# A change to a kernel

A Trainium2 kernel in raw Bass. Each change is traced through the code before it is run; then its result is given, and at the end why.

## The inputs

From the reference program:

~~~python
kernel_name = 'mk_macaron_d1_jaxref_r4_0318c1'
_drawn_inputs = setup_inputs
def setup_inputs(seed: int=0):
    np.random.seed(seed)
    _w = jnp.asarray
    def _L0_attn_setup():
        import jax, jax.numpy as jnp
        import numpy as np
        NUM_HEADS = 16
        ROPE_BASE = 10000.0
        QK_GAIN_INIT = 12.0
        EPS = 1e-06
        ROPE_MASK = jnp.asarray(np.tile([1.0, 0.0], NUM_HEADS // 2), dtype=jnp.float32)
        def _rope_cos_sin(seqlen, head_dim, dtype):
            half = head_dim // 2
            inv_freq = ROPE_BASE ** (-jnp.arange(0, half, dtype=jnp.float32) / half)
            theta = jnp.arange(seqlen, dtype=jnp.float32)[:, None] * inv_freq[None, :]
            return (jnp.cos(theta).astype(dtype), jnp.sin(theta).astype(dtype))
        def _apply_rope(t, cos, sin):
            d2 = t.shape[-1] // 2
            t1, t2 = (t[..., :d2], t[..., d2:])
            c = cos[None, :, None, :]
            s = sin[None, :, None, :]
            return jnp.concatenate([t1 * c - t2 * s, t1 * s + t2 * c], axis=-1)
        def _unit_norm(t):
            return t * jax.lax.rsqrt(jnp.sum(t * t, axis=-1, keepdims=True) + EPS)
        key = jax.random.key(seed)
        k0, k1, k2 = jax.random.split(key, 3)
        B, S, Dm = (2, 512, 512)
        x = jax.random.normal(k0, (B, S, Dm), dtype=jnp.float32)
        w_qkv = jax.random.normal(k1, (Dm, 3 * Dm), dtype=jnp.float32) * Dm ** (-0.5)
        w_out = jax.random.normal(k2, (Dm, Dm), dtype=jnp.float32) * Dm ** (-0.5)
        q_gain = jnp.full((NUM_HEADS,), QK_GAIN_INIT, dtype=jnp.float32)
        return {'x': x, 'w_qkv': w_qkv, 'w_out': w_out, 'q_gain': q_gain}
    _L0_attn_in = _L0_attn_setup()
    def _L0_ffn_setup():
        import jax, jax.numpy as jnp
        import numpy as np
        DIM_IN = 512
        DIM_HIDDEN = 2048
        key = jax.random.key(seed)
        k_x, k_g, k_u, k_d = jax.random.split(key, 4)
        s_in = 1.0 / np.sqrt(DIM_IN)
        s_hid = 1.0 / np.sqrt(DIM_HIDDEN)
        x = jax.random.normal(k_x, (4, 512, DIM_IN), dtype=jnp.float32)
        w_gate = jax.random.uniform(k_g, (DIM_HIDDEN, DIM_IN), jnp.float32, -s_in, s_in)
        w_up = jax.random.uniform(k_u, (DIM_HIDDEN, DIM_IN), jnp.float32, -s_in, s_in)
        w_down = jax.random.uniform(k_d, (DIM_IN, DIM_HIDDEN), jnp.float32, -s_hid, s_hid)
        return {'x': x, 'w_gate': w_gate, 'w_up': w_up, 'w_down': w_down}
    _L0_ffn_in = _L0_ffn_setup()
    _d = {'L0_attn_x': _L0_attn_in['x'], 'L0_attn_w_qkv': _L0_attn_in['w_qkv'], 'L0_attn_w_out': _L0_attn_in['w_out'], 'L0_attn_q_gain': _L0_attn_in['q_gain'], 'L0_ffn_w_gate': _L0_ffn_in['w_gate'], 'L0_ffn_w_up': _L0_ffn_in['w_up'], 'L0_ffn_w_down': _L0_ffn_in['w_down']}
    _x0 = _d['L0_attn_x']
    _d['L0_attn_x'] = jax.random.normal(jax.random.fold_in(jax.random.key(seed), 1), (8, 512, 512), dtype=_x0.dtype)
    del _x0
    return _d
def setup_inputs(seed=0):
    import zlib
    import numpy as np
    out = dict(_drawn_inputs(seed))
    spreads = {'L0_attn_q_gain': (12.0, 0.2)}
    factors = {}
    for name, (base, spread) in spreads.items():
        noise = np.random.default_rng([zlib.crc32(name.encode()), seed]).standard_normal(out[name].shape)
        drawn = base * np.exp(spread * noise) if base else spread * noise
        out[name] = jnp.asarray(drawn.astype(out[name].dtype))
    for name, factor in factors.items():
        out[name] = (out[name] * factor).astype(out[name].dtype)
    return out
~~~

## The kernel

This version passes the check below. Parts that the changes do not touch are left out, as marked.

~~~python
import concourse.bass as bass
from concourse import mybir
from concourse.alu_op_type import AluOpType as ALU
ACT = mybir.ActivationFunctionType
AX_X = mybir.AxisListType.X
RMAX = bass.bass_isa.ReduceOp.max
F32, F16, BF16, I32 = mybir.dt.float32, mybir.dt.float16, mybir.dt.bfloat16, mybir.dt.int32
P = 128
B, S, D, H = 8, 512, 512, 16
HD = D // H
HID = 2048
KC = D // P
TT = S // P
HC = HID // P
HH = H // 2
TH = S // 2
QKV_UNITS = ((0, 2, 3, 3, 2), (1, 2, 3, 3, 2))
GH = 4
ST = 3 * HD
MR = 2 * GH
VW = 2 * HD + 2
YW = 2 * HD + 1
SW = P * TT * (TT + 1) // 2
LN_EPS, QK_EPS = 1e-5, 1e-6
LEAST = 2.0 ** -60
MASKED = -1e36
EXP_BITS = 0x7F800000
LN2 = 0.6931471805599453
def build(nc, x, w_qkv, w_out, q_gain, w_gate, w_up, w_down, rope, out):
    def sb(name, cols, dt):
        return nc.alloc_sbuf_tensor(name, [P, cols], dt)
    WG = sb("WG", 2 * KC * HID, F16)[:, :].rearrange("p (s k n) -> p s k n", s=2, k=KC)
    WU = sb("WU", 2 * KC * HID, F16)[:, :].rearrange("p (s k n) -> p s k n", s=2, k=KC)
    WD = sb("WD", 2 * HC * D, F16)[:, :].rearrange("p (s k n) -> p s k n", s=2, k=HC)
    WQ = sb("WQ", 2 * KC * 3 * D, F16)[:, :].rearrange("p (s k n) -> p s k n", s=2, k=KC)
    WO = sb("WO", 2 * KC * D, F16)[:, :].rearrange("p (s k n) -> p s k n", s=2, k=KC)
    at, place = 0, {}
# ... lines 38 to 43 left out
    def words(name, first=0, n=None):
        a, size = place[name]
        n = size - first if n is None else n
        assert first + n <= size
        return arena[:, a + first:a + first + n]
    def halves(name, first=0, n=None):
        return words(name, first, n).bitcast(F16)
# ... lines 51 to 53 left out
    XT = [halves(n).rearrange("p (s k n) -> p s k n", s=2, k=KC) for n in ("xt", "xt2")]
    YT = [halves(n, 0, 2 * S).rearrange("p (s k n) -> p s k n", s=2, k=2) for n in ("yt", "xt")]
    QT = halves("qt").rearrange("p (h n) -> p h n", h=HH)
    KT = halves("kt").rearrange("p (h n) -> p h n", h=HH)
    V = halves("v").rearrange("p (t h c) -> p t h c", t=TT, h=HH)
    P32 = words("work", 0, SW)
    PHI = halves("work", SW, SW // 2)
    PLO = halves("work", SW + SW // 2, SW // 2)
# ... lines 62 to 66 left out
    STK = halves("work", 5 * D, HH * ST).rearrange("p (h c) -> p h c", h=2 * HH)
    fH = [words("ffn", TH * i, TH) for i in range(2)]
    HP = [[halves("ffn", 2 * TH + TH * q + TH // 2 * i, TH // 2) for q in range(2)] for i in range(2)]
    RAW = [arena[:, 2048 * (i + 1):2048 * (i + 2)].rearrange("p (i d) -> p i d", i=4) for i in range(4)]
    WD32 = arena[:, 2048:2048 + HC * D]
    assert place["v"][0] >= 2048 + HC * D and at - KC * 3 * D >= place["work"][0]
    RAWQ = arena[:, at - KC * 3 * D:at].rearrange("p (k n) -> p k n", k=KC)
    WDflat, WQflat = WD.rearrange("p s k n -> p (s k n)").bitcast(F32), WQ.rearrange("p s k n -> p (s k n)").bitcast(F32)
    RAWD = [WDflat[:, HID * i:HID * (i + 1)] for i in range(4)]
    RAWO = WQflat[:, 0:KC * D]
# ... lines 77 to 106 left out
    mneg = sb("mneg", TT * HH, F32)
    mst = sb("mst", TT * MR, F16)
    yrec = sb("yrec", GH * TT, F32)
    carrier = sb("carrier", 3 * TT, F32)
    lnbias = sb("lnbias", 1, F32)
    psum = nc.alloc_psum_tensor("psum", [P, 8 * 512], F32)
    def ps(b, a=0, n=512):
        return psum[:, b * 512 + a:b * 512 + a + n]
    def ps16(b):
        return psum[:, b * 512:(b + 1) * 512].bitcast(F16)
    def turn_bank(u, t):
        return 2 if t % 2 and u != 2 else 3
    QSEG = {3: 0, 2: 512, 0: 896, 1: 1024}
    KSEG = {0: 0, 1: 512, 3: 896, 2: 1024}
    QBANKS, KBANKS = ((3,), (2, 0), (1,)), ((0,), (1, 3), (2,))
    PCOLS = (slice(0, 512), slice(512, SW))
    names = """c_in raw0 raw1 raw2 raw3 down_in qkv_in out_in c_made wscaled wsent w_tr w_hi w_lo
        dn_tr dn_st gmax_in gmax_all scales wd_hi wd_lo sel_done pro_hi pro_lo dve_pro pool_pro
        x_in0 x_in1 stored0 stored1 x1_done x2_done out_ready var_ready rstd_ready xn_done xt_ps xt_hi xt_lo
        qk_ps v_ps qs_done sq_done vhi_done vlo_done ssq_ready r_ready qn_done rope_done
# ... lines 127 to 129 left out
    s = {n: nc.alloc_semaphore(n) for n in names.split()}
    def per(eng, it, ahead):
        def wait(name, n, k, batch=0):
            eng.wait_ge(s[name], it * n + (ahead + batch) * n + k)
        return wait
    def per_step(wait, fill):
        place_of = {fi: j for j, fi in enumerate(stream(fill))}
        def step(name, f, i, back=0):
            j = place_of[f, i] - back
            if fill is not False:
                wait(name, 2 * STEPS, j + 1 - STEPS)
            elif j >= 0:
                wait(name, 2 * STEPS, j + 1)
        return step
    STEPS = 2 * HC
    AHEAD = 2
    def stream(fill):
        first = [(0, i) for i in range(STEPS)] if fill is not None else []
        second = [(1, i) for i in range(STEPS)] if fill is not False else []
        return second[:AHEAD] + first + second[AHEAD:]
    def ffn_units(steps, j):
        n = len(steps)
        down = [("down",) + steps[j - 2]] if j >= 2 else []
        gate, up = ([[(name,) + steps[j]] for name in ("gate", "up")] if j < n else ([], []))
        units = [gate, up, down] if down and down[0][2] == HC else [down, gate, up]
        if 1 <= j <= n:
            units[0] = units[0] + [("gated",) + steps[j - 1]]
            units[1] = units[1] + [("parts",) + steps[j - 1]]
        if down and down[0][2] % HC == HC - 1:
            units[2] = units[2] + [("residual", down[0][1], down[0][2] // HC)]
        if j >= n:
            units = [sum(units, [])]
        return [u for u in units if u]
    def order(fill):
        o = []
        steps = stream(fill)
        units = [ffn_units(steps, j) for j in range(len(steps) + 2)]
        if fill is None:
            before = {0: [("norm", 3, 2), ("turn", 3, 2), ("norm", 3, 3), ("split", 3, 2)], 1: [("turn", 3, 3), ("split", 3, 3)]}
            for j, point in enumerate(units):
                o += sum(point, []) + before.get(j, [])
            return o
        def point():
            o.extend(sum(units.pop(0), []))
        if fill:
            (g0, u0), (a0, g1, u1), (d0, g2, u2) = (units.pop(0) for _ in range(3))
            o += [("norm", 3, 2), ("stats", 0, 0)] + g0 + [("turn", 3, 2), ("norm", 3, 3), ("stats", 0, 1), ("split", 3, 2)]
            o += u0 + [("turn", 3, 3), ("norm", 0, 0), ("split", 3, 3)] + a0 + g1
            o += [("turn", 0, 0), ("norm", 0, 1), ("split", 0, 0)] + u1
            o += [("turn", 0, 1)] + d0 + [("split", 0, 1)] + g2 + u2
        else:
            o += [("stats", 0, 0), ("stats", 0, 1), ("norm", 0, 0), ("turn", 0, 0), ("norm", 0, 1), ("split", 0, 0),
                  ("turn", 0, 1), ("split", 0, 1)]
            point()
        late = {0: [("stats", 0, 2)], 1: [("norm", 0, 2), ("turn", 0, 2), ("stats", 0, 3)],
                2: [("split", 0, 2), ("norm", 0, 3), ("turn", 0, 3)], 3: [("split", 0, 3)],
                HC + 2: [("stats", 1, 0)], HC + 3: [("norm", 1, 0), ("turn", 1, 0), ("stats", 1, 1)], HC + 4: [("split", 1, 0)],
                HC + 5: [("norm", 1, 1), ("turn", 1, 1)], HC + 6: [("split", 1, 1)]}
        if not fill:
            late.update({4: [("magnitude", 0, 0)], 5: [("magnitude", 0, 1)], 6: [("magnitude", 0, 2)],
                         7: [("magnitude", 0, 3)], 8: [("magnitude", 1, 0)], 10: [("scales", 0, 0)], 12: [("weights", 1, 0)],
                         14: [("weights", 0, 0)], 15: [("weights", 0, 1)], 16: [("weights", 0, 2)], 17: [("weights", 0, 3)]})
        for i in range(STEPS + 2):
            if i:
                point()
            o += late.get(i, [])
        pieces = sum(units, [])
        def some(n=1):
            for _ in range(n):
                if len(pieces) > 1:
                    o.extend(pieces.pop(0))
        some(2)
        o += [("stats", 1, 2), ("stats", 1, 3)]
        some(1)
        for hf in range(2):
            turns = []
            for t in range(TT + 1):
                if t < TT:
                    o.append(("qkv", hf, t))
                o += turns
                turns = []
                if t < TT and not fill:
                    o.append(("qkv out", hf, t))
                if t:
                    o.append(("unit", hf, t - 1))
                if hf == 0 and t == 0:
                    o += [("norm", 1, 2), ("turn", 1, 2), ("norm", 1, 3), ("split", 1, 2)]
                if t < TT and fill:
                    o.append(("qkv out", hf, t))
                elif t == TT:
                    some(2)
                if t == 0:
                    o += [("y turn", 0, 1)] if hf else []
                    some()
                    o += [] if hf else [("turn", 1, 3), ("split", 1, 3)]
                if t:
                    o.append(("stack", hf, t - 1))
                some(QKV_UNITS[hf][t])
                if t:
                    turns = [("stack turn", hf, t - 1), ("stack out", hf, t - 1)]
                if fill or t == TT:
                    o += turns
                    turns = []
            some()
            for h in range(GH):
                o += [("scores max", hf, h), ("row max", hf, h)]
                if h == GH - 1:
                    o.append(("maxima", hf, 0))
                some()
            o.append(("max rows", hf, 0))
            some()
            for h in range(HH):
                o.append(("scores", hf, h))
                if h:
                    o += [("values", hf, h - 1), ("y out", hf, h - 1)]
                o.append(("exp", hf, h))
                some()
                if h == GH + 1:
                    o.append(("y turn", hf, 0))
                if h < GH:
                    some()
                    o += [("scores max", hf, GH + h), ("row max", hf, GH + h)]
                    if h == GH - 1:
                        o.append(("maxima", hf, 1))
                    some()
                else:
                    some()
                if h == GH - 1:
                    o.append(("max rows", hf, 1))
                    some()
            if hf == 0:
                some()
            else:
                o.append(("out part", 0, 0))
            o += [("values", hf, HH - 1), ("y out", hf, HH - 1)]
        o += sum(pieces, [])
        o += [("out part", 0, 1), ("y turn", 1, 1), ("out part", 0, 2), ("out", 0, 0), ("out residual", 0, 0), ("stats", 2, 0),
              ("out", 0, 1), ("out residual", 0, 1), ("norm", 2, 0), ("out", 0, 2), ("stats", 2, 1),
              ("out part", 0, 3), ("turn", 2, 0), ("norm", 2, 1), ("out residual", 0, 2), ("split", 2, 0),
              ("out", 0, 3), ("turn", 2, 1), ("out residual", 0, 3), ("split", 2, 1), ("stats", 2, 2), ("stats", 2, 3)]
        return o
    def run(stages, fill):
        for name, a, b in order(fill):
            if name in stages:
                stages[name](a, b)
    with nc.Block() as block:
        @block.sync
        def _(sp):
            def half_of(batch, th):
                return batch[th * TH:(th + 1) * TH, :].rearrange("(t p) d -> p t d", p=P)
            sp.dma_start(ropev, rope.rearrange("(t p) c -> p t c", p=P)).then_inc(s["c_in"], 16)
            sp.dma_start(gain[:, 0:H], q_gain.rearrange("(a n) -> a n", a=1).broadcast_to([P, H])).then_inc(s["c_in"], 16)
            for j in range(8):
                w = (w_gate if j < 4 else w_up)[(j % 4) * 512:(j % 4 + 1) * 512, :]
                if j >= 4:
                    sp.wait_ge(s["w_tr"], j - 3)
# ... lines 286 to 302 left out
                sp.dma_start(half_of(out[B - 1], th), xb[:, 2 * th:2 * th + 2, :]).then_inc(s[f"stored{th}"], 16)
            for th in range(2):
                sp.wait_ge(s[f"stored{th}"], 16 * B)
        @block.gpsimd
        def _(pool):
            n = [0]
            def link(ins):
                n[0] += 1
                ins.then_inc(s["pool_pro"], 1)
                pool.wait_ge(s["pool_pro"], n[0])
            for m in (ident, ident16, identb, maskq, maskk):
                link(nc.gpsimd.memset(m[:, :], 0.0))
            link(nc.gpsimd.memset(mhalf[:, :], -0.5))
            link(nc.gpsimd.memset(mst[:, :], 0.0))
            link(nc.gpsimd.memset(halves("v"), 1.0))
            for m in (ident, ident16, identb):
                link(nc.gpsimd.affine_select(out=m[:, :], in_=m[:, :], compare_op=ALU.not_equal, fill=1.0,
                                             base=0, pattern=[[-1, P]], channel_multiplier=1))
            link(nc.gpsimd.affine_select(out=maskq[:, :], in_=maskq[:, :], compare_op=ALU.is_ge, fill=MASKED,
                                         base=0, pattern=[[-1, P]], channel_multiplier=1))
            nc.gpsimd.affine_select(out=maskk[:, :], in_=maskk[:, :], compare_op=ALU.is_ge, fill=MASKED,
                                    base=0, pattern=[[1, P]], channel_multiplier=-1).then_inc(s["c_made"], 1)
            pool.wait_ge(s["gmax_in"], 1)
            nc.gpsimd.partition_all_reduce(gall[:, 0:1], gmax[:, 0:1], P, RMAX).then_inc(s["gmax_all"], 1)
            pool.wait_ge(s["wd_lo"], 4)
            kr = KT[ST:ST + MR, :, :]
            link(nc.gpsimd.memset(kr, 4096.0))
            krv = KT[ST:ST + MR, :, :].rearrange("p (a g) n -> p a g n", g=GH)
            link(nc.gpsimd.affine_select(out=krv, in_=krv, compare_op=ALU.is_ge, fill=0.0, base=0,
                                         pattern=[[0, 2], [-2, GH], [0, S]], channel_multiplier=1))
            nc.gpsimd.affine_select(out=krv, in_=krv, compare_op=ALU.is_ge, fill=0.0, base=1,
                                    pattern=[[0, 2], [2, GH], [0, S]], channel_multiplier=-1).then_inc(s["sel_done"], 1)
            pool.wait_ge(s["sel_done"], 1)
            def batch(it, ahead, fill):
                wait = per(pool, it, ahead)
                turns = [0]
                def stats(u, t):
                    wait("var_ready", 12, 4 * u + t + 1)
                    nc.gpsimd.tensor_tensor(rstd[:, t:t + 1], var2[:, t:t + 1], mhalf[:, 0:1], ALU.pow).then_inc(s["rstd_ready"], 1)
                def qkv_out(hf, t):
                    i, c = hf * TT + t, slice(16 * (t % 2), 16 * (t % 2) + 16)
                    wait("ssq_ready", 8, i + 1)
                    nc.gpsimd.tensor_tensor(rn[:, c], ss2[:, c], mhalf[:, :], ALU.pow).then_inc(s["r_ready"], 1)
                def rotate(hf, t):
                    i = hf * TT + t
                    wait("qn_done", 8, i + 1)
                    ev = qn[t % 2].rearrange("p (e o c) -> p e o c", o=2, c=HD)[:, :, 0, :]
                    U = ropeU.rearrange("p (e c) -> p e c", c=HD)
                    W = ropeV.rearrange("p (e c) -> p e c", c=HD)
                    hw = HD // 2
                    def table(a, w):
                        return ropev[:, t, a:a + w].unsqueeze(1).broadcast_to([P, HH, w])
                    nc.gpsimd.tensor_tensor(U, ev, table(0, HD), ALU.mult)
                    nc.gpsimd.tensor_tensor(W[:, :, 0:hw], ev[:, :, hw:HD], table(HD, hw), ALU.mult)
                    turns[0] += 1
                    nc.gpsimd.tensor_tensor(W[:, :, hw:HD], ev[:, :, 0:hw], table(HD + hw, hw), ALU.mult).then_inc(s["pool_chain"], 1)
                    wait("pool_chain", 8, turns[0])
                    nc.gpsimd.tensor_tensor(ev, U, W, ALU.add).then_inc(s["rope_done"], 1)
                def scales(*_):
                    pool.wait_ge(s["gmax_in"], 3)
                    nc.gpsimd.partition_all_reduce(gall[:, 1:3], gmax[:, 1:3], P, RMAX).then_inc(s["gmax_all"], 1)
                run({"stats": stats, "qkv out": qkv_out, "unit": rotate, "scales": scales}, fill)
            batch(0, 0, False)
            with pool.Fori(0, B - 1) as it:
                batch(it, 1, True)
        @block.scalar
        def _(act):
            def scale_rows(j):
                act.wait_ge(s["wsent"], j + 1)
                for i in range(4):
                    c, r = 4 * j + i, RAW[j % 4][:, i, :]
                    ins = nc.scalar.activation(r, r, ACT.Copy, scale=wscale[:, c:c + 1])
                ins.then_inc(s["wscaled"], 1)
            scale_rows(0)
            for j in range(8):
                if j + 1 < 8:
                    scale_rows(j + 1)
                act.wait_ge(s["w_tr"], j + 1)
                W = WG if j < 4 else WU
                for k in range(KC):
                    nc.scalar.activation(W[:, 0, k, (j % 4) * 512:(j % 4 + 1) * 512], ps((j % 2) * 4 + k), ACT.Copy).then_inc(s["w_hi"], 1)
            act.wait_ge(s["scales"], 1)
            for q in range(4):
                nc.scalar.activation(WD[:, 0, 4 * q:4 * q + 4, :], WD32[:, 2048 * q:2048 * (q + 1)].rearrange("p (k n) -> p k n", n=D),
                                     ACT.Copy, scale=gscale[:, 0:1]).then_inc(s["wd_hi"], 1)
            def batch(it, ahead, fill):
                wait = per(act, it, ahead)
                step = per_step(wait, fill)
                def split(u, t):
                    if u < 3:
                        wait("xt_ps", 12, 4 * u + t + 1)
                    else:
                        wait("xt_ps", 12, 8 + t + 1, -1)
                    nc.scalar.activation(XT[u // 2][:, 0, :, t * P:(t + 1) * P], ps(turn_bank(u, t)).rearrange("p (k n) -> p k n", k=KC), ACT.Copy).then_inc(s["xt_hi"], 1)
                def qkv_out(hf, t):
                    i, b2 = hf * TT + t, t % 2
                    wait("qk_ps", 8, i + 1)
                    if t >= 2:
                        wait("st_lo", 8, i - 1)
                    nc.scalar.activation(qn[b2], ps(0), ACT.Square, scale=unscale[:, 1:2]).then_inc(s["sq_done"], 1)
                    nc.scalar.activation(qs[b2], ps(0), ACT.Copy, scale=unscale[:, 1:2]).then_inc(s["qs_done"], 1)
                    wait("v_ps", 8, i + 1)
                    nc.scalar.activation(V[:, t, :, HD:2 * HD], ps(1, 0, 256).rearrange("p (h c) -> p h c", c=HD),
                                         ACT.Copy, scale=2.0 ** -17).then_inc(s["vhi_done"], 1)
                def stack(hf, t):
                    i = hf * TT + t
                    wait("rope_done", 8, i + 1)
                    if t:
                        wait("kt_ps", 8, i)
                    q3 = qn[t % 2].rearrange("p (h c) -> p h c", c=HD)
                    nc.scalar.activation(STK[:, :, 0:HD], q3, ACT.Copy)
                    nc.scalar.activation(STK[:, 0:HH, HD:2 * HD], q3[:, 0:HH, :], ACT.Copy)
                    nc.scalar.activation(STK[:, HH:2 * HH, 2 * HD:ST], q3[:, HH:2 * HH, :], ACT.Copy).then_inc(s["st_hi"], 1)
                def stack_out(hf, t):
                    wait("qt_ps", 8, hf * TT + t + 1)
                    nc.scalar.activation(QT[0:ST, :, t * P:(t + 1) * P], ps16(2)[0:ST, :].rearrange("p (h n) -> p h n", h=HH),
                                         ACT.Copy).then_inc(s["qt_ev"], 1)
                def max_rows(hf, g):
                    wait("mt_ps", 4, hf * 2 + g + 1)
                    nc.scalar.activation(QT[ST:ST + MR, g * GH, :], ps16(3)[ST:ST + MR, 0:S], ACT.Copy).then_inc(s["mt_copied"], 1)
                def exp(hf, h):
                    k = hf * HH + h
# ... lines 425 to 434 left out
                def y_turn(hf, g):
                    k = hf * 2 + g
                    wait("yt_ps", 4, k + 1)
                    nc.scalar.activation(YT[hf][:, 0, g, :], ps(3), ACT.Copy).then_inc(s["yt_hi"], 1)
                def gated(f, i):
                    step("gu_ps", f, i)
                    step("h_lo", f, i, 2)
                    nc.scalar.activation(fH[i % 2], ps(4 + i % 2, 0, TH), ACT.Tanh, scale=tscale[:, i % HC:i % HC + 1]).then_inc(s["tanh_done"], 1)
                def parts(f, i):
                    step("gated", f, i)
                    step("down_done", f, i, 2)
                    nc.scalar.activation(HP[i % 2][0], fH[i % 2], ACT.Copy).then_inc(s["h_hi"], 1)
                def weights(out_, k):
                    if out_:
                        act.wait_ge(s["scales"], 2)
                        nc.scalar.activation(WO[:, 0], RAWO.rearrange("p (k n) -> p k n", k=KC), ACT.Copy, scale=gscale[:, 2:3]).then_inc(s["pro_hi"], 1)
                    else:
                        act.wait_ge(s["pro_lo"], 1)
                        nc.scalar.activation(WQ[:, 0, k], RAWQ[:, k], ACT.Copy, scale=gscale[:, 1:2]).then_inc(s["pro_hi"], 1)
# ... lines 454 to 461 left out
        def _(dve):
            V_ = nc.vector
            n = [0]
            def link(ins):
                n[0] += 1
                ins.then_inc(s["dve_pro"], 1)
                dve.wait_ge(s["dve_pro"], n[0])
            def power_of_two(out, in_):
                link(V_.tensor_scalar(out, in_, LEAST, None, ALU.max))
                link(V_.tensor_scalar(out.bitcast(I32), out.bitcast(I32), EXP_BITS, None, ALU.bitwise_and))
# ... lines 472 to 479 left out
            def w_scales(j):
                c = slice(4 * j, 4 * j + 4)
                dve.wait_ge(s[f"raw{j % 4}"], 16 * (j // 4 + 1))
                link(V_.tensor_reduce(wmax[:, c], RAW[j % 4], AX_X, ALU.max, apply_absolute_value=True))
                power_of_two(wpow[:, c], wmax[:, c])
                link(V_.reciprocal(wrec[:, c], wpow[:, c]))
                V_.tensor_scalar(wscale[:, c], wrec[:, c], 2.0 ** 13, None, ALU.mult).then_inc(s["wsent"], 1)
            w_scales(0)
            w_scales(1)
            for j in range(8):
                if j + 2 < 8:
                    w_scales(j + 2)
                W = WG if j < 4 else WU
# ... lines 493 to 506 left out
            V_.tensor_reduce(gmax[:, 0:1], WD32, AX_X, ALU.max, apply_absolute_value=True).then_inc(s["gmax_in"], 1)
            dve.wait_ge(s["gmax_all"], 1)
            power_of_two(gpow[:, 0:1], gall[:, 0:1])
            link(V_.reciprocal(grec[:, 0:1], gpow[:, 0:1]))
            link(V_.tensor_scalar(unscale[:, 0:1], gpow[:, 0:1], 2.0 ** -14, None, ALU.mult))
            V_.tensor_scalar(gscale[:, 0:1], grec[:, 0:1], 2.0 ** 13, None, ALU.mult).then_inc(s["scales"], 1)
            dve.wait_ge(s["scales"], 1)
            for q in range(4):
                dve.wait_ge(s["wd_hi"], q + 1)
                V_.scalar_tensor_tensor(out=WD[:, 1, 4 * q:4 * q + 4, :].rearrange("p k n -> p (k n)"), in0=WD32[:, 2048 * q:2048 * (q + 1)], scalar=gscale[:, 0:1],
                                        in1=WD[:, 0, 4 * q:4 * q + 4, :].rearrange("p k n -> p (k n)"), op0=ALU.mult, op1=ALU.subtract).then_inc(s["wd_lo"], 1)
            pro_link = link
            LINKS = 3 * TT * 2 + 2 * TT * 2 + 4 + H * 2
            def batch(it, ahead, fill):
                wait = per(dve, it, ahead)
                step = per_step(wait, fill)
                n = [0]
                def link(ins):
                    n[0] += 1
                    ins.then_inc(s["dve_chain"], 1)
                    wait("dve_chain", LINKS, n[0])
                def stats(u, t):
                    src = (xa, xa, xb)[u]
                    if u == 0:
                        wait(f"x_in{t // 2}", 16, 16)
                    else:
                        wait(f"x{u}_done", TT, t + 1)
                    n[0] += 1
                    V_.bn_stats(stat[:, 6 * t:6 * t + 6], src[:, t, :]).then_inc(s["dve_chain"], 1)
                    wait("dve_chain", LINKS, n[0])
                    V_.memset(carrier[:, 4 * u + t:4 * u + t + 1], 0.0)
                    link(V_.bn_aggr(mv[:, 2 * t:2 * t + 2], stat[:, 6 * t:6 * t + 6]))
                    V_.tensor_scalar(var2[:, t:t + 1], mv[:, 2 * t + 1:2 * t + 2], LN_EPS, 2.0 ** -18, ALU.add, ALU.mult).then_inc(s["var_ready"], 1)
                def norm(u, t):
                    src = (xa, xa, xb, xb)[u]
                    k, batch = (4 * u + t, 0) if u < 3 else (8 + t, -1)
                    wait("rstd_ready", 12, k + 1, batch)
                    if k >= 2 or fill is not False:
                        wait("xt_ps", 12, k - 1, batch)
                    if t % 2 and u == 2:
                        wait("s2_ps", 32, 32)
                    V_.tensor_scalar(xn[t % 2], src[:, t, :], mv[:, 2 * t:2 * t + 1], rstd[:, t:t + 1], ALU.subtract, ALU.mult).then_inc(s["xn_done"], 1)
                def split(u, t):
                    if u < 3:
                        wait("xt_hi", 12, 4 * u + t + 1)
                    else:
                        wait("xt_hi", 12, 8 + t + 1, -1)
                    c = slice(t * P, (t + 1) * P)
                    V_.tensor_tensor(XT[u // 2][:, 1, :, c], ps(turn_bank(u, t)).rearrange("p (k n) -> p k n", k=KC), XT[u // 2][:, 0, :, c], ALU.subtract).then_inc(s["xt_lo"], 1)
                def gated(f, i):
                    g, u = ps(4 + i % 2, 0, TH), ps(4 + i % 2, TH, TH)
                    step("tanh_done", f, i)
                    V_.scalar_tensor_tensor(out=fH[i % 2], in0=fH[i % 2], scalar=1.0, in1=g, op0=ALU.add, op1=ALU.mult).then_inc(s["a_done"], 1)
                    step("a_done", f, i)
                    V_.scalar_tensor_tensor(out=fH[i % 2], in0=fH[i % 2], scalar=2.0 ** -50, in1=u, op0=ALU.mult, op1=ALU.mult).then_inc(s["gated"], 1)
                def parts(f, i):
                    step("h_hi", f, i)
                    V_.tensor_tensor(HP[i % 2][1], fH[i % 2], HP[i % 2][0], ALU.subtract).then_inc(s["h_lo"], 1)
                def residual(f, th):
                    step("down_done", f, HC * (th + 1) - 1)
                    dst, name = ((xa, "x1_done"), (xb, "out_ready"))[f]
                    for t in (2 * th, 2 * th + 1):
                        V_.scalar_tensor_tensor(out=dst[:, t, :], in0=ps(6 * f + t % 2), scalar=unscale[:, 0:1], in1=dst[:, t, :],
                                                op0=ALU.mult, op1=ALU.add).then_inc(s[name], 1)
                def qkv_out(hf, t):
                    i, c = hf * TT + t, slice(16 * (t % 2), 16 * (t % 2) + 16)
                    wait("sq_done", 8, i + 1)
                    link(V_.tensor_reduce(ss[:, c], qn[t % 2].rearrange("p (h c) -> p h c", c=HD), AX_X, ALU.add))
                    V_.tensor_scalar(ss2[:, c], ss[:, c], QK_EPS, 2.0 ** -24, ALU.add, ALU.mult).then_inc(s["ssq_ready"], 1)
                    wait("vhi_done", 8, i + 1)
                    V_.scalar_tensor_tensor(out=V[:, t, :, 0:HD], in0=ps(1, 0, 256).rearrange("p (h c) -> p h c", c=HD), scalar=2.0 ** -17,
                                            in1=V[:, t, :, HD:2 * HD], op0=ALU.mult, op1=ALU.subtract).then_inc(s["vlo_done"], 1)
                def unit(hf, t):
                    i, b2 = hf * TT + t, t % 2
                    wait("r_ready", 8, i + 1)
                    wait("qs_done", 8, i + 1)
                    link(V_.tensor_tensor(rn[:, 16 * b2:16 * b2 + HH], rn[:, 16 * b2:16 * b2 + HH], gain[:, 4 * H + hf * HH:4 * H + (hf + 1) * HH], ALU.mult))
                    V_.tensor_tensor(qn[b2].rearrange("p (h c) -> p h c", c=HD), qs[b2].rearrange("p (h c) -> p h c", c=HD),
                                     rn[:, 16 * b2:16 * b2 + 16].unsqueeze(2).broadcast_to([P, 2 * HH, HD]), ALU.mult).then_inc(s["qn_done"], 1)
                def stack(hf, t):
                    wait("st_hi", 8, hf * TT + t + 1)
                    q3 = qn[t % 2].rearrange("p (h c) -> p h c", c=HD)
                    V_.tensor_tensor(STK[:, 0:HH, 2 * HD:ST], q3[:, 0:HH, :], STK[:, 0:HH, 0:HD], ALU.subtract)
                    V_.tensor_tensor(STK[:, HH:2 * HH, HD:2 * HD], q3[:, HH:2 * HH, :], STK[:, HH:2 * HH, 0:HD], ALU.subtract).then_inc(s["st_lo"], 1)
                def stack_out(hf, t):
                    wait("kt_ps", 8, hf * TT + t + 1)
                    V_.tensor_copy(KT[0:ST, :, t * P:(t + 1) * P], ps16(3)[0:ST, :].rearrange("p (h n) -> p h n", h=HH)).then_inc(s["kt_ev"], 1)
                mnegv = mneg[:, :].rearrange("p (t h) -> p t h", t=TT)
                mstv = mst[:, :].rearrange("p (t h c) -> p t h c", t=TT, c=2)
                def row_max(hf, h):
                    for bank, tiles in enumerate(QBANKS):
                        wait("s1_ps", 48, 3 * (hf * HH + h) + bank + 1)
                        for t in tiles:
                            ins = V_.tensor_reduce(mnegv[:, t, h:h + 1], ps(0, QSEG[t], (t + 1) * P), AX_X, ALU.max, negate=True)
                        ins.then_inc(s["smax_done"], 1)
                def maxima(hf, g):
                    k = hf * 2 + g
                    wait("smax_done", 48, 3 * (hf * HH + (g + 1) * GH))
                    if k:
                        wait("mt_ps", 4, k)
                    src = mnegv[:, :, g * GH:(g + 1) * GH]
                    link(V_.tensor_scalar(mstv[:, :, :, 0], src, 2.0 ** -12, None, ALU.mult))
                    V_.scalar_tensor_tensor(out=mstv[:, :, :, 1], in0=src, scalar=2.0 ** -12, in1=mstv[:, :, :, 0], op0=ALU.mult, op1=ALU.subtract).then_inc(s["mst_done"], 1)
                def max_rows(hf, g):
                    wait("mt_copied", 4, hf * 2 + g + 1)
                    V_.tensor_copy(QT[ST:ST + MR, g * GH + 1:(g + 1) * GH, :],
                                   QT[ST:ST + MR, g * GH, :].unsqueeze(1).broadcast_to([MR, GH - 1, S])).then_inc(s["mrow_done"], 1)
                def exp(hf, h):
                    for m, c in enumerate(PCOLS):
                        wait("phi_done", 32, 2 * (hf * HH + h) + m + 1)
                        V_.tensor_tensor(PLO[:, c], P32[:, c], PHI[:, c], ALU.subtract).then_inc(s["plo_done"], 1)
                def y_out(hf, h):
                    wait("pv_ps", 16, hf * HH + h + 1)
                    if h % GH == 0 and hf:
                        wait("yt_ps", 4, h // GH + 1)
                    yv = Yf[h // GH][:, :, h % GH, :]
                    yp = ps(3, 0, TT * YW).rearrange("p (t c) -> p t c", t=TT)
                    n[0] += 1
                    rec = yrec[:, h % GH * TT:(h % GH + 1) * TT]
                    V_.reciprocal(rec, yp[:, :, 2 * HD]).then_inc(s["dve_chain"], 1)
                    link(V_.tensor_copy(yv, yp[:, :, 0:HD]))
                    V_.tensor_tensor(yv, yp[:, :, HD:2 * HD], yv, ALU.add).then_inc(s["y_read"], 1)
                    wait("y_read", 16, hf * HH + h + 1)
                    V_.tensor_tensor(yv, yv, rec.unsqueeze(2).broadcast_to([P, TT, HD]), ALU.mult).then_inc(s["ynorm_done"], 1)
                def y_turn(hf, g):
                    wait("yt_hi", 4, hf * 2 + g + 1)
                    V_.tensor_tensor(YT[hf][:, 1, g, :], ps(3), YT[hf][:, 0, g, :], ALU.subtract).then_inc(s["yt_lo"], 1)
                def out_residual(_, t):
                    wait("op_ps", TT, t + 1)
                    if t % 2 == 0 and fill:
                        wait(f"stored{t // 2}", 16, 16, -1)
                    V_.scalar_tensor_tensor(out=xb[:, t, :], in0=ps(t % 3), scalar=unscale[:, 2:3], in1=xa[:, t, :], op0=ALU.mult, op1=ALU.add).then_inc(s["x2_done"], 1)
                def magnitude(out_, k):
                    dve.wait_ge(s["out_in" if out_ else "qkv_in"], 16)
                    if out_:
                        pro_link(V_.tensor_reduce(gmax[:, 2:3], RAWO, AX_X, ALU.max, apply_absolute_value=True))
                    else:
                        pro_link(V_.tensor_reduce(qmax[:, k:k + 1], RAWQ[:, k], AX_X, ALU.max, apply_absolute_value=True))
                def scales(*_):
                    V_.tensor_reduce(gmax[:, 1:2], qmax[:, :], AX_X, ALU.max).then_inc(s["gmax_in"], 2)
                    dve.wait_ge(s["gmax_all"], 2)
                    power_of_two(gpow[:, 1:3], gall[:, 1:3])
                    pro_link(V_.reciprocal(grec[:, 1:3], gpow[:, 1:3]))
                    pro_link(V_.tensor_scalar(unscale[:, 1:2], gpow[:, 1:2], 2.0 ** -22, None, ALU.mult))
                    pro_link(V_.scalar_tensor_tensor(out=unscale[:, 2:3], in0=gpow[:, 1:2], scalar=2.0 ** -18, in1=gpow[:, 2:3], op0=ALU.mult, op1=ALU.mult))
                    V_.tensor_scalar(gscale[:, 1:3], grec[:, 1:3], 2.0 ** 13, None, ALU.mult).then_inc(s["scales"], 1)
                    dve.wait_ge(s["scales"], 2)
                def weights(out_, k):
                    dve.wait_ge(s["pro_hi"], 1 if out_ else k + 2)
                    W, raw, c = ((WO, RAWO, 2) if out_ else (WQ[:, :, k:k + 1], RAWQ[:, k], 1))
                    V_.scalar_tensor_tensor(out=W[:, 1].rearrange("p k n -> p (k n)"), in0=raw, scalar=gscale[:, c:c + 1],
                                            in1=W[:, 0].rearrange("p k n -> p (k n)"), op0=ALU.mult, op1=ALU.subtract).then_inc(s["pro_lo"], 1)
                run({"magnitude": magnitude, "scales": scales, "weights": weights,
                     "stats": stats, "norm": norm, "split": split, "gated": gated, "parts": parts, "residual": residual,
                     "qkv out": qkv_out, "unit": unit, "stack": stack, "stack out": stack_out, "row max": row_max,
                     "maxima": maxima, "max rows": max_rows, "exp": exp, "y out": y_out, "y turn": y_turn, "out residual": out_residual}, fill)
                assert fill is None or n[0] == LINKS, (n[0], LINKS)
# ... lines 664 to 668 left out
        def _(pe):
            T_ = nc.tensor
            def three(o, lhs, rhs, first, last):
                T_.matmul(o, lhs(0), rhs(0), start=first, stop=False)
                T_.matmul(o, lhs(0), rhs(1), start=False, stop=False)
                return T_.matmul(o, lhs(1), rhs(0), start=False, stop=last)
            pe.wait_ge(s["c_made"], 1)
            for j in range(8):
                pe.wait_ge(s["wscaled"], j + 1)
                if j >= 2:
                    pe.wait_ge(s["w_lo"], 4 * (j - 1))
                for k in range(KC):
                    for i in range(4):
                        ins = T_.transpose(ps((j % 2) * 4 + k, i * P, P), RAW[j % 4][:, i, k * P:(k + 1) * P], ident[:, :])
                ins.then_inc(s["w_tr"], 1)
            pe.wait_ge(s["down_in"], 64)
            pe.wait_ge(s["w_lo"], 32)
            for m in range(16):
                q, t = m // 4, m % 4
                if m >= 8:
                    pe.wait_ge(s["dn_st"], m - 7)
                for i in range(4):
                    ins = T_.transpose(ps(m % 8, i * P, P), RAWD[t][:, (4 * q + i) * P:(4 * q + i + 1) * P], ident[:, :])
                ins.then_inc(s["dn_tr"], 1)
            pe.wait_ge(s["wd_lo"], 4)
            pe.wait_ge(s["sel_done"], 1)
            def batch(it, ahead, fill):
                wait = per(pe, it, ahead)
                step = per_step(wait, fill)
                bank3 = [("xt_lo", 12, 10, -1) if fill is not False else None]
                bank2 = [None]
                scored = [None]
                def take(last, *reader):
                    if last[0]:
                        wait(*last[0])
                    last[0] = reader
                def turn(u, t):
                    k, batch = (4 * u + t, 0) if u < 3 else (8 + t, -1)
                    wait("xn_done", 12, k + 1, batch)
                    take(bank3 if turn_bank(u, t) == 3 else bank2, "xt_lo", 12, k + 1, batch)
                    for kc in range(KC):
                        ins = T_.transpose(ps(turn_bank(u, t), kc * P, P), xn[t % 2][:, kc * P:(kc + 1) * P], ident[:, :])
                    ins.then_inc(s["xt_ps"], 1)
                def half_product(f, i, W, at):
                    th, c = i // HC, i % HC
                    for kc in range(KC):
                        ins = three(ps(4 + i % 2, at, TH), lambda q: W[:, q, kc, c * P:(c + 1) * P],
                                    lambda q: XT[f][:, q, kc, th * TH:(th + 1) * TH], kc == 0, kc == KC - 1)
                    return ins
                def gate(f, i):
                    step("gated", f, i, 2)
                    if i % HC == 0:
                        wait("xt_lo", 12, 8 * f + 2 * (i // HC + 1), -f)
                    half_product(f, i, WG, 0)
                def up(f, i):
                    half_product(f, i, WU, TH).then_inc(s["gu_ps"], 1)
                def down(f, i):
                    th, c = i // HC, i % HC
                    step("h_lo", f, i)
                    if c == 0 and th:
                        wait(("x1_done", "out_ready")[f], TT, 2, -f)
                    elif c == 0 and f == 0 and fill:
                        wait("x2_done", TT, TT, -1)
                    for t in range(2):
                        ins = three(ps(6 * f + t), lambda q: HP[i % 2][q][:, t * P:(t + 1) * P], lambda q: WD[:, q, c, :], c == 0, c == HC - 1)
                    ins.then_inc(s["down_done"], 1)
                def qkv(hf, t):
                    i = hf * TT + t
                    if hf == 0:
                        wait("xt_lo", 12, 4 + t + 1)
                    if t:
                        wait("qs_done", 8, i)
                        wait("vlo_done", 8, i)
                    elif hf:
                        wait("phi_done", 32, 2 * HH)
                    else:
                        wait("x1_done", TT, TT)
                    if fill is False and i == 0:
                        wait("pro_lo", 0, 1 + KC)
                    for kc in range(KC):
                        ins = three(ps(0).rearrange("p (a n) -> p a n", a=2), lambda q: XT[0][:, q, kc, t * P:(t + 1) * P],
                                    lambda q: WQ[:, q, kc, 0:2 * D].rearrange("p (a n) -> p a n", a=2)[:, :, hf * 256:(hf + 1) * 256], kc == 0, kc == KC - 1)
                    ins.then_inc(s["qk_ps"], 1)
                    for kc in range(KC):
                        ins = three(ps(1, 0, 256), lambda q: XT[0][:, q, kc, t * P:(t + 1) * P],
                                    lambda q: WQ[:, q, kc, 2 * D + hf * 256:2 * D + (hf + 1) * 256], kc == 0, kc == KC - 1)
                    ins.then_inc(s["v_ps"], 1)
                def stack_turn(hf, t):
                    i = hf * TT + t
                    wait("st_lo", 8, i + 1)
                    if i == 0:
                        wait(*bank2[0])
                    elif t:
                        wait("qt_ev", 8, i)
                    for h in range(HH):
                        ins = T_.transpose(ps16(2)[0:ST, h * P:(h + 1) * P], STK[:, h, :], ident16[:, :])
                    ins.then_inc(s["qt_ps"], 1)
                    take(bank3, "kt_ev", 8, i + 1)
                    for h in range(HH):
                        ins = T_.transpose(ps16(3)[0:ST, h * P:(h + 1) * P], STK[:, HH + h, :], ident16[:, :])
                    ins.then_inc(s["kt_ps"], 1)
                def bank_free(bank):
                    if scored[0]:
                        name, k = scored[0]
                        if name == "smax_done":
                            wait(name, 48, 3 * k + bank + 1)
                        else:
                            wait(name, 32, 2 * k + min(bank, 1) + 1)
                def scores_max(hf, h):
# ... lines 778 to 782 left out
                    for bank, tiles in enumerate(QBANKS):
                        bank_free(bank)
                        for t in tiles:
                            w = (t + 1) * P
                            T_.matmul(ps(0, QSEG[t], w), QT[0:ST, h, t * P:(t + 1) * P], KT[0:ST, h, 0:w], start=True, stop=False)
                            ins = T_.matmul(ps(0, QSEG[t] + t * P, P), identb[:, :], maskq[:, :], start=False, stop=True)
                        ins.then_inc(s["s1_ps"], 1)
                    scored[0] = ("smax_done", k)
                def max_rows(hf, g):
                    wait("mst_done", 4, hf * 2 + g + 1)
                    take(bank3, "mt_copied", 4, hf * 2 + g + 1)
                    for t in range(TT):
                        ins = T_.transpose(ps16(3)[ST:ST + MR, t * P:(t + 1) * P], mst[:, t * MR:(t + 1) * MR], ident16[:, :])
                    ins.then_inc(s["mt_ps"], 1)
                def scores(hf, h):
                    k = hf * HH + h
                    if h % GH == 0:
                        wait("mt_copied", 4, k // GH + 1)
                    elif h % GH == 1:
                        wait("mrow_done", 4, k // GH + 1)
                    for bank, tiles in enumerate(KBANKS):
                        bank_free(bank)
                        for t in tiles:
                            w = (TT - t) * P
                            T_.matmul(ps(0, KSEG[t], w), KT[0:ST + MR, h, t * P:(t + 1) * P], QT[0:ST + MR, h, t * P:S], start=True, stop=False)
                            ins = T_.matmul(ps(0, KSEG[t], P), identb[:, :], maskk[:, :], start=False, stop=True)
                        if bank != 1:
                            ins.then_inc(s["s2_ps"], 1)
                    scored[0] = ("phi_done", k)
                def values(hf, h):
                    k = hf * HH + h
                    wait("plo_done", 32, 2 * (k + 1))
                    take(bank3, "y_read", 16, k + 1)
                    for t in range(TT):
                        for kt in range(t + 1):
                            c = KSEG[kt] + (t - kt) * P
                            T_.matmul(ps(3, t * YW, YW), PHI[:, c:c + P], V[:, kt, h, 0:YW], start=kt == 0, stop=False)
                            ins = T_.matmul(ps(3, t * YW + HD, HD + 1), PLO[:, c:c + P], V[:, kt, h, HD:YW], start=False, stop=kt == t)
                    ins.then_inc(s["pv_ps"], 1)
                def y_turn(hf, g):
                    k = hf * 2 + g
                    wait("ynorm_done", 16, GH * (k + 1))
                    take(bank3, "yt_lo", 4, k + 1)
                    for t in range(TT):
                        ins = T_.transpose(ps(3, t * P, P), Yf[g][:, t].rearrange("p h c -> p (h c)"), ident[:, :])
                    ins.then_inc(s["yt_ps"], 1)
                def out_chunks(t, chunks):
                    for kc in chunks:
                        ins = three(ps(t % 3), lambda q: YT[kc // 2][:, q, kc % 2, t * P:(t + 1) * P], lambda q: WO[:, q, kc, :], kc == 0, kc == KC - 1)
                    return ins
                def out_part(_, t):
                    if t == 3:
                        wait("x2_done", TT, 1)
                    elif t == 0:
                        wait("yt_lo", 4, 3)
                        wait("phi_done", 32, 32)
                    out_chunks(t, range(KC - 1))
                def out_product(_, t):
                    wait("yt_lo", 4, 4)
                    out_chunks(t, [KC - 1]).then_inc(s["op_ps"], 1)
# ... lines 843 to 849 left out
_INS = ["L0_attn_x", "L0_attn_w_qkv", "L0_attn_w_out", "L0_attn_q_gain", "L0_ffn_w_gate", "L0_ffn_w_up", "L0_ffn_w_down"]
def rope_table():
    import numpy as np
    half = HD // 2
    freq = np.float32(10000.0) ** (-np.arange(half, dtype=np.float32) / np.float32(half))
    theta = np.arange(S, dtype=np.float32)[:, None] * freq[None, :]
    c, sn = np.cos(theta), np.sin(theta)
    return np.concatenate([c, c, -sn, sn], axis=1).astype(np.float32)
def kernel(**inputs):
# ... lines 859 to 863 left out
    for name in _INS:
        a = np.ascontiguousarray(inputs[name])
        arrays[f"in_{name}"] = a
        args.append(nc.dram_tensor(f"in_{name}", a.shape, F32, kind="ExternalInput").ap())
    arrays["rope_table"] = rope_table()
    args.append(nc.dram_tensor("rope_table", (S, 64), F32, kind="ExternalInput").ap())
    args.append(nc.dram_tensor("out", (B, S, D), F32, kind="ExternalOutput").ap())
# ... lines 871 to 874 left out
~~~

## The check

Each version is built for the chip and then run in the instruction-level simulator with its race detector on. The run must end, and the outputs must be finite and agree with the reference within bounds. A version can fail by a data race, a semaphore race, a deadlock, NaN or inf, wrong values, a read of memory that it has not written, or a refusal by the build. The simulator fills memory that was never written with NaN and refuses most reads of bytes that still belong to an earlier tile.

## Change 1, to the kernel above

~~~diff
--- before.py
+++ after.py
@@ -187,7 +187,7 @@
                 HC + 5: [("norm", 1, 1), ("turn", 1, 1)], HC + 6: [("split", 1, 1)]}
         if not fill:
             late.update({4: [("magnitude", 0, 0)], 5: [("magnitude", 0, 1)], 6: [("magnitude", 0, 2)],
-                         7: [("magnitude", 0, 3)], 8: [("magnitude", 1, 0)], 10: [("scales", 0, 0)], 12: [("weights", 1, 0)],
+                         7: [("magnitude", 0, 3)], 8: [("magnitude", 1, 0)], 10: [("scales", 0, 0)], 11: [("pickers", 0, 0)], 12: [("weights", 1, 0)],
                          14: [("weights", 0, 0)], 15: [("weights", 0, 1)], 16: [("weights", 0, 2)], 17: [("weights", 0, 3)]})
         for i in range(STEPS + 2):
             if i:
@@ -214,9 +214,9 @@
                     o.append(("unit", hf, t - 1))
                 if hf == 0 and t == 0:
                     o += [("norm", 1, 2), ("turn", 1, 2), ("norm", 1, 3), ("split", 1, 2)]
-                if t < TT and fill:
-                    o.append(("qkv out", hf, t))
-                elif t == TT:
+                if t < TT:
+                    o += ([("qkv out", hf, t)] if fill else []) + [("power", hf, t)]
+                else:
                     some(2)
                 if t == 0:
                     o += [("y turn", 0, 1)] if hf else []
@@ -324,22 +324,13 @@
                                     base=0, pattern=[[1, P]], channel_multiplier=-1).then_inc(s["c_made"], 1)
             pool.wait_ge(s["gmax_in"], 1)
             nc.gpsimd.partition_all_reduce(gall[:, 0:1], gmax[:, 0:1], P, RMAX).then_inc(s["gmax_all"], 1)
-            pool.wait_ge(s["wd_lo"], 4)
-            kr = KT[ST:ST + MR, :, :]
-            link(nc.gpsimd.memset(kr, 4096.0))
-            krv = KT[ST:ST + MR, :, :].rearrange("p (a g) n -> p a g n", g=GH)
-            link(nc.gpsimd.affine_select(out=krv, in_=krv, compare_op=ALU.is_ge, fill=0.0, base=0,
-                                         pattern=[[0, 2], [-2, GH], [0, S]], channel_multiplier=1))
-            nc.gpsimd.affine_select(out=krv, in_=krv, compare_op=ALU.is_ge, fill=0.0, base=1,
-                                    pattern=[[0, 2], [2, GH], [0, S]], channel_multiplier=-1).then_inc(s["sel_done"], 1)
-            pool.wait_ge(s["sel_done"], 1)
             def batch(it, ahead, fill):
                 wait = per(pool, it, ahead)
                 turns = [0]
                 def stats(u, t):
                     wait("var_ready", 12, 4 * u + t + 1)
                     nc.gpsimd.tensor_tensor(rstd[:, t:t + 1], var2[:, t:t + 1], mhalf[:, 0:1], ALU.pow).then_inc(s["rstd_ready"], 1)
-                def qkv_out(hf, t):
+                def power(hf, t):
                     i, c = hf * TT + t, slice(16 * (t % 2), 16 * (t % 2) + 16)
                     wait("ssq_ready", 8, i + 1)
                     nc.gpsimd.tensor_tensor(rn[:, c], ss2[:, c], mhalf[:, :], ALU.pow).then_inc(s["r_ready"], 1)
@@ -361,7 +352,17 @@
                 def scales(*_):
                     pool.wait_ge(s["gmax_in"], 3)
                     nc.gpsimd.partition_all_reduce(gall[:, 1:3], gmax[:, 1:3], P, RMAX).then_inc(s["gmax_all"], 1)
-                run({"stats": stats, "qkv out": qkv_out, "unit": rotate, "scales": scales}, fill)
+                def pickers(*_):
+                    pool.wait_ge(s["wd_lo"], 4)
+                    pool.wait_ge(s["gmax_all"], 2)
+                    kr = KT[ST:ST + MR, :, :]
+                    krv = kr.rearrange("p (a g) n -> p a g n", g=GH)
+                    link(nc.gpsimd.memset(kr, 4096.0))
+                    link(nc.gpsimd.affine_select(out=krv, in_=krv, compare_op=ALU.is_ge, fill=0.0, base=0,
+                                                 pattern=[[0, 2], [-2, GH], [0, S]], channel_multiplier=1))
+                    nc.gpsimd.affine_select(out=krv, in_=krv, compare_op=ALU.is_ge, fill=0.0, base=1,
+                                            pattern=[[0, 2], [2, GH], [0, S]], channel_multiplier=-1).then_inc(s["sel_done"], 1)
+                run({"stats": stats, "power": power, "unit": rotate, "scales": scales, "pickers": pickers}, fill)
             batch(0, 0, False)
             with pool.Fori(0, B - 1) as it:
                 batch(it, 1, True)
@@ -691,7 +692,6 @@
                     ins = T_.transpose(ps(m % 8, i * P, P), RAWD[t][:, (4 * q + i) * P:(4 * q + i + 1) * P], ident[:, :])
                 ins.then_inc(s["dn_tr"], 1)
             pe.wait_ge(s["wd_lo"], 4)
-            pe.wait_ge(s["sel_done"], 1)
             def batch(it, ahead, fill):
                 wait = per(pe, it, ahead)
                 step = per_step(wait, fill)
@@ -745,6 +745,7 @@
                         wait("x1_done", TT, TT)
                     if fill is False and i == 0:
                         wait("pro_lo", 0, 1 + KC)
+                        wait("sel_done", 0, 1)
                     for kc in range(KC):
                         ins = three(ps(0).rearrange("p (a n) -> p a n", a=2), lambda q: XT[0][:, q, kc, t * P:(t + 1) * P],
                                     lambda q: WQ[:, q, kc, 0:2 * D].rearrange("p (a n) -> p a n", a=2)[:, :, hf * 256:(hf + 1) * 256], kc == 0, kc == KC - 1)
~~~

### Trace

1. Hunks in order.
- `late`: adds `("pickers", 0, 0)` at key 11, only when `not fill`.
- `order`: adds `("power", hf, t)` for `t < TT`; `elif t == TT` becomes `else`.
- Pool prologue: removes the writes to `KT[ST:ST + MR]` (partitions 96 to 103), `wait_ge(wd_lo, 4)`, the `sel_done` increment and `wait_ge(sel_done, 1)`.
- Pool `qkv_out` is renamed `power` (`ssq_ready`, `r_ready`, `ss2`, `rn`).
- New pool stage `pickers`: the removed writes, behind `wd_lo >= 4` and `gmax_all >= 2`.
- PE prologue: removes `wait_ge(sel_done, 1)`.
- PE `qkv`: adds `wait("sel_done", 0, 1)` for `fill is False and i == 0`.

2. Is the order otherwise unchanged? `order(None)` returns before `late`, so `pickers` appears only for `fill=False`, once. Previously, `t < TT` without fill took neither branch, and `some(2)` ran only at `t == TT`. Now `some(2)` still runs only at `t == 4`. Engines without a `power` or `pickers` stage skip those names in `run`. With fill, `power` directly follows `qkv out`, so the pool stream inside `Fori` is identical. PE, ACT and DVE streams are the same for every fill.

3. Pool order in batch 0, with `fill=False`. Before: power(0), power(1), rotate(0), power(2), rotate(1), power(3), rotate(2), rotate(3). After: power(0), rotate(0), power(1), rotate(1), power(2), rotate(2), power(3), rotate(3). Increment counts stay 8 for `r_ready` and `rope_done`, each in index order. The DVE order is qkv out(0), qkv out(1), unit(0), stack(0), qkv out(2), stack out(0), unit(1), and so on.

Can this deadlock? rotate(t-1) waits for `qn_done >= i`, from unit(t-1), which waits for `r_ready >= i`, from power(t-1), earlier on pool. power(t) waits for `ssq_ready >= i + 1` from DVE qkv out(t), which precedes unit(t-1) on DVE and needs `sq_done` and `vhi_done` from ACT. For t=2, ACT waits for `st_lo >= 1`, from stack(0), which needs rotate(0), now earlier than before. For hf=1, t=3 (i=7), ACT waits for `st_lo >= 6` from stack(1,1), needing rotate(1,1), which precedes power(1,2). No cycle forms.

4. Does the later `power` expose `ss2` or `rn`? DVE qkv out(t+2) rewrites the `ss2` slot that power(t) reads. For t=0, qkv out(2) comes after unit(0) on DVE, which executed `wait("r_ready", 8, i + 1)`; that is the completion of power(0). For t=1, qkv out(3) follows unit(1) with `r_ready >= 2`. Across halves, qkv out(1,1) follows unit(0,3) with `r_ready >= 4`. power(t+2) overwrites the `rn` slot that unit(t) reads: pool has already run rotate(t) with `wait("qn_done", 8, i + 1)`, incremented by the last read of `rn` in unit(t). rotate(t+1) also stands in between now. `ropeU` and `ropeV` between consecutive rotates: rotate(t+1) waits for `qn_done` from unit(t+1), which follows DVE stack(t), behind `st_hi` and `rope_done`. The swap leaves that ordering as it was.

5. Waits removed from the pool prologue. `wait_ge(wd_lo, 4)` guarded the KT writes against `WD32`, and it also stood before all pool stats. Pool stats(0,0) writes `rstd` after `var_ready >= 1`, which DVE increments in its batch. `mhalf` is written under `link`. Nothing in pool stats touches `WD32` or `KT`. The removed `wait_ge(sel_done, 1)` separated the last `affine_select` from later pool work, which does not touch partitions 96 to 103 of KT. In `pickers` the next pool instruction is stats(1,0), on `rstd`, `var2`, `mhalf`: disjoint. The removed prologue waits also followed the first `partition_all_reduce` (`gall[:, 0:1]`); DVE reads it behind `gmax_all >= 1`, and pool `scales` waits for `gmax_in >= 3`, which DVE raises after that wait. The Trainium skill, "GPSIMD Engine Reference", warns that consecutive Pool instructions are not a barrier between cores; inside `pickers` each rewrite of `kr` is separated by `link`, and `gmax_all >= 2` waits for the pool's own second reduce.

6. `link` inside `pickers`. Pool `batch` defines no local `link`, so the outer one with absolute counter `n` applies. The prologue makes 5+1+1+1+3+1 = 12 links, and `pickers` takes 13 and 14, as the removed block did. It is traced once, in `batch(0, 0, False)`, outside `Fori`. `pool_pro` stays consistent.

7. Does the later KT write collide with aliased arena bytes? The layout lines 38 to 43 are left out. The assert gives `place["v"][0] >= 2048 + HC * D` = 10240 words, so `WD32` and `RAW` cover words 2048 to 10240, before `v`; the `wd_lo >= 4` wait is kept for them. `RAWQ` starts at `at - 6144 >= place["work"][0]`, so it overlaps `work` and what follows. If `kt` lay inside `RAWQ`, the old write, made after `wd_lo` and before `weights` at keys 14 to 17 read `RAWQ`, would have spoiled `WQ` or raced with the load. The sync lines that issue `qkv_in` are left out, so one case remains open: a load placed after `sel_done`. A sync wait for `sel_done` before `qkv_in` would now deadlock, since `pickers` follows `scales`, which needs `magnitude` and `qkv_in`. No printed line shows such a wait, and the diff leaves the sync block untouched. In the `sb` views `kt` is listed before `v` and `work`; `kt` has its own name in `place`, and `XT`, `xa`, `fH`, `HP` use other names. The printed lines show no live FFN buffer on those bytes.

8. Can `pickers` or the new PE wait block? `wd_lo` reaches 4 in the DVE prologue. `gmax_all` reaches 2 from pool `scales` at key 10, earlier in the same stream. So `sel_done` depends only on DVE `scales` raising `gmax_in` to 3, at key 10, long before PE reaches qkv(0,0). `wait("sel_done", 0, 1)` evaluates to `0*0 + (ahead+0)*0 + 1 = 1`, the same form as `wait("pro_lo", 0, 1 + KC)`. `sel_done` has one increment, so no wait can be met by a different one. Pool stats(1,0) at key 18 is merely delayed by three instructions.

9. Readers of the picker rows. PE `scores` reads `KT[0:ST + MR, h, ...]` after qkv(0,0) in the PE stream, hence after `sel_done >= 1`; later batches follow in the same stream. The PE batch calls (lines 843 to 849) are left out; the existing `pro_lo` wait shows that the `fill is False` batch runs there. Before qkv(0,0), PE touches `XT`, `WG`, `WU`, `WD`, `HP`, `xn`, none of them KT. DVE `stack_out` writes `KT[0:ST]`, partitions 0 to 95, disjoint, and it follows `kt_ps`, behind the PE wait. The removed PE wait sat after `wd_lo >= 4`, which stays; the constants are covered by `c_made`. The Trainium skill, "SBUF — State Buffer", describes the port shared by DVE and GpSimd as a lock that blocks, so overlap with FFN vector work costs time only. Operands are SBUF, with the same shapes as before; `krv` is the same view.

10. Weighing. No printed line yields a race, a count mismatch or a cycle. The riskiest new access is the pool write to `KT[ST:ST + MR]` in the middle of the first FFN, closed against `WD32` by `pool.wait_ge(s["wd_lo"], 4)` and against its reader by `wait("sel_done", 0, 1)`. The remaining risk is in the omitted layout and sync lines. The version is expected to pass.

Verdict before the run: it passes the check (chance of passing: 85 in 100).

### Result

The version failed with a data race.

~~~text
RaceCondition: Serialization hazard (Pool instruction with Q7 core 0 reading SBUF partitions 96-111 then Pool instruction with Q7 core 6 reading SBUF partitions 96-111): the earlier instruction is Pool instruction #30 and engine Pool is only synchronized with Pool instructions through #29 when the current instruction issues; two Q7 cores both reading, or both writing, the same 16 SBUF partitions at the same time can corrupt data and hang the Pool engine (seen on trn2 hardware). Make the Pool engine wait for the earlier instruction's completion before it issues the current one.
Earlier instruction:
I-174 :  PL TensorScalarAffineSelect wait:S[pool_pro]>=14 out=[dt.float16@arena_set+3708672:[[38472, 8], [1, 4096]]] in=[R[Pool_zero], dt.float16@arena_set+3708672:[[38472, 8], [1, 4096]]] base=1 pattern=[[0, 2], [2, 4], [0, 512]] channel_multiplier=-1 compare_op=AluOpType.is_ge fill_value=nan  update:S[sel_done]++1
Current instruction:
I-176 :  PL TensorTensor wait:S[var_ready]>=5 out=[dt.float32@rstd_set:[[4, 128], [1, 1]]] in=[dt.float32@var2_set:[[4, 128], [1, 1]], dt.float32@mhalf_set:[[16, 128], [1, 1]]] op=AluOpType.pow  update:S[rstd_ready]++1
~~~

## Trying a fix

The message pairs the last `affine_select` of `pickers`, Pool instruction #30, with the `pow` of `stats(1, 0)`, which waits for `var_ready` >= 5. Q7 cores are counted from the operand's start partition: `kr` starts at partition 96, so core 0 serves 96-111; `rstd`, `var2` and `mhalf` start at 0, so core 6 serves the same 16 partitions. Both read them, and Pool is synchronized only through #29. Disjoint bytes do not help. Change 1 dropped `pool.wait_ge(s["sel_done"], 1)`, which had held later Pool work. Pool must wait for #30 before its next instruction. The end of `pickers` is the place: it runs once, outside `Fori`, and covers whichever stage follows. On entry `gmax_all` >= 2 holds the memset behind the second reduce, and `link` separates the three writes. The other Pool operands in the batch start at partition 0.

~~~diff
--- before.py
+++ after.py
@@ -363,4 +363,5 @@
                     nc.gpsimd.affine_select(out=krv, in_=krv, compare_op=ALU.is_ge, fill=0.0, base=1,
                                             pattern=[[0, 2], [2, GH], [0, S]], channel_multiplier=-1).then_inc(s["sel_done"], 1)
+                    pool.wait_ge(s["sel_done"], 1)
                 run({"stats": stats, "power": power, "unit": rotate, "scales": scales, "pickers": pickers}, fill)
             batch(0, 0, False)
~~~

The wait makes #30 complete before `stats(1, 0)` issues. Its single increment comes from that instruction, so no cycle or miscount arises. The message's offset 3708672 is 96 * 38472 + 15360 halves, so `kt` begins at word 7680 and ends at 9728: inside `WD32`, guarded by `wd_lo`, and below `RAWQ`, which starts at 19236 - 6144 = 13092. A hidden fault in the reordered `power` and `rotate` stages remains the main risk, and a small one. Chance of passing: 93 in 100.

The patched version passed the check.

The run confirms that a completion wait at the exit of `pickers` is enough, and with it the reordered `power` and `rotate` stages pass; a chip was not run. The patch cures the fault and keeps the change, giving up only the overlap of the last `affine_select` with `stats(1, 0)`. The forecast's 19236 as the value of `at` is a guess at left-out lines: the message gives only the row length.

## Why change 1 failed

The deciding rule comes from the message: two Q7 cores must not both read, or both write, one 16-partition group at once, whatever the bytes. Before the change the pool waited for `sel_done` in its prologue, before any batch stage. In the failing version DVE raises the count that `stats` awaits without waiting for `sel_done`, and PE waits for it only later, in `qkv`. The message reports corruption and hangs seen on trn2.

The trace in hindsight. Step 5 listed the removed wait and dismissed it: "the next pool instruction is stats(1,0), on `rstd`, `var2`, `mhalf`: disjoint." It named the right pair but assumed that disjoint bytes make two pool instructions independent, comparing tensors and not partition groups or cores.

The printed code carried two signs. The old `pool.wait_ge(s["sel_done"], 1)` made pool wait for its own instruction although no later pool instruction touches `KT`, so it had no purpose in terms of bytes. The new `pool.wait_ge(s["gmax_all"], 2)` fences the entry of `pickers` against pool's own previous instruction in the same way, while the exit had no fence. Step 10's "No printed line yields a race" followed from that dismissal.

Step 3 misorders DVE: `o += turns` precedes `qkv out`, so stack out(0) comes before qkv out(2). This does not affect the result: the patched version keeps the new order of `power` and `rotate` and passes. The 14 links of step 6 match the message.

To carry over. When a pool instruction is moved or a pool wait is removed, check each pair of pool instructions that can now be in flight together. Where their operands start at different partitions, as `KT[ST:ST + MR]` at 96 and `rstd` at 0 do, and two different Q7 cores would both read, or both write, the same 16 partitions, the later one must not issue before the earlier one is complete. A wait on the earlier one's semaphore gives that, and so does a chain of waits through another engine; that the tensors differ does not. A removed wait of an engine on its own semaphore needs its purpose identified before it is called redundant.
